# A change to a kernel

A Trainium2 kernel in Tile. Each change is traced through the code before it is run; then its result is given, and at the end why.

## The inputs

From the reference program:

~~~python
kernel_name = 'mk_decoder_preln_d1_seqx_r2_07b9dd'
~~~

The reference program's inputs, by name, type and shape:

~~~text
x: float32 [2, 2048, 512]
ctx_1024: float32 [2, 154, 512]
L0_attn_w_qkv: float32 [512, 1536]
L0_attn_proj_matrix: float32 [16, 32, 128]
L0_attn_w_out: float32 [512, 512]
L0_attn_b_out: float32 [512]
L0_xattn_Wq: float32 [512, 512]
L0_xattn_bq: float32 [512]
L0_xattn_Wk: float32 [512, 512]
L0_xattn_bk: float32 [512]
L0_xattn_Wv: float32 [512, 512]
L0_xattn_bv: float32 [512]
L0_xattn_Wo: float32 [512, 512]
L0_xattn_bo: float32 [512]
L0_ffn_router_w: float32 [512, 8]
L0_ffn_w_gate: float32 [8, 512, 256]
L0_ffn_w_up: float32 [8, 512, 256]
L0_ffn_w_down: float32 [8, 256, 512]
L0_ffn_ws_gate: float32 [512, 512]
L0_ffn_ws_up: float32 [512, 512]
L0_ffn_ws_down: float32 [512, 512]
~~~

## The kernel

This version passes the check below. Parts that the changes do not touch are left out, as marked.

~~~python
import math
from contextlib import ExitStack
import concourse.bass as bass
import concourse.tile as tile
from concourse import mybir
from concourse.masks import make_identity
from concourse._compat import with_exitstack
F32 = mybir.dt.float32
FR = mybir.dt.float32r
AF = mybir.ActivationFunctionType
ALU = mybir.AluOpType
AX = mybir.AxisListType
PSUM = bass.MemoryType.PSUM
DRAM = bass.MemoryType.DRAM
P = 128
D = 512
NC = D // P
H = 16
HD = 32
FEAT = 128
TB = 512
NT = TB // P
E = 8
TOPK = 6
F = 256
NF = F // P
LN_EPS = 1e-5
Z_EPS = 1e-8
LAG = 3
SC = 4
GROUP = 2
@with_exitstack
def decoder_layer(
    ctx: ExitStack,
    tc: tile.TileContext,
    x: bass.AP,
    ctx_t: bass.AP,
    w_qkv: bass.AP,
    proj: bass.AP,
    w_out: bass.AP,
    b_out: bass.AP,
    wq_t: bass.AP,
    wk_t: bass.AP,
    wv_t: bass.AP,
    wo_t: bass.AP,
    bq: bass.AP,
    bk: bass.AP,
    bv: bass.AP,
    bo: bass.AP,
    router_w: bass.AP,
    w_gate: bass.AP,
    w_up: bass.AP,
# ... lines 53 to 58 left out
):
    nc = tc.nc
    tokens = x.shape[0]
    nblk = tokens // TB
    bpb = nblk // batches
    keys = ctx_t.shape[1] // batches
    const = ctx.enter_context(tc.tile_pool(name="const", bufs=1))
    big = ctx.enter_context(tc.tile_pool(name="big", bufs=17))
    work = ctx.enter_context(tc.tile_pool(name="work", bufs=4))
    small = ctx.enter_context(tc.tile_pool(name="small", bufs=4))
    ps = ctx.enter_context(tc.tile_pool(name="ps", bufs=8 - SC, space=PSUM))
    sc = ctx.enter_context(tc.tile_pool(name="sc", bufs=SC, space=PSUM))
    dram = ctx.enter_context(tc.tile_pool(name="dram", bufs=1, space=DRAM))
    summed_up = ctx.enter_context(ExitStack())
    rows = ctx.enter_context(ExitStack())
    rowp = rows.enter_context(tc.tile_pool(name="rowp", bufs=1, side="right"))
    kvp = summed_up.enter_context(tc.tile_pool(name="kvp", bufs=4, side="right"))
    attending = ctx.enter_context(ExitStack())
    early = attending.enter_context(tc.tile_pool(name="early", bufs=5))
    ident = const.tile([P, P], F32, name="ident")
    make_identity(nc, ident)
    power = const.tile([P, 1], F32, name="power")
    nc.gpsimd.memset(power, -0.5)
    ones = const.tile([P, HD], F32, name="ones")
    nc.gpsimd.memset(ones, 1.0)
    def chunked(w):
        return w.rearrange("(c p) n -> p c n", p=P)
    def bank(name):
        return ps.tile([P, 512], F32, tag="ps", name=name)
    def eight(shape, dtype, name):
        return big.tile(shape, dtype, tag="b8", name=name)
    def half(name, dtype=F32):
        return work.tile([P, 512], dtype, tag="kp", name=name, bufs=9)
    def pair_of(name, n=TB):
        return work.tile([P, 2, n], FR, tag="hl", name=name, bufs=4)
    def tile_of(d, b, t):
        at = b * TB + t * P
        return d[at : at + P, :]
    def load_row(d, name):
        row = rowp.tile([P, D], F32, tag="row", name=name)
        nc.sync.dma_start(out=row, in_=d.to_broadcast([P, D]))
        return row
    def low(dst, src, hi, eng=None):
        (eng or nc.vector).tensor_tensor(dst, src, hi.bitcast(F32), ALU.subtract)
    def load_weight(w, name):
        raw = eight([P, NC, w.shape[1]], F32, f"raw_{name}")
        for k in range(NC):
            nc.sync.dma_start(out=raw[:, k], in_=w[k * P : (k + 1) * P, :])
        return [raw[:, k] for k in range(NC)]
    def split_weight(raw, name, busy=False):
        hi = eight([P, NC, D], FR, f"{name}_hi")
        lo = eight([P, NC, D], FR, f"{name}_lo")
        for k in range(NC):
            if isinstance(raw, list):
# ... lines 113 to 115 left out
            if busy:
                nc.gpsimd.tensor_scalar(hi[:, k], part, 1.0, None, ALU.mult)
            else:
                nc.scalar.copy(hi[:, k], part)
            low(lo[:, k], part, hi[:, k], nc.gpsimd if busy or k % 2 else nc.vector)
        return hi, lo
    TERMS = ((0, 0), (1, 0), (0, 1))
    def product(dst, pairs):
        todo = [(a[i], b[j]) for a, b in pairs for i, j in TERMS]
        for n, (a, b) in enumerate(todo):
            nc.tensor.matmul(dst, lhsT=a, rhs=b, start=n == 0, stop=n == len(todo) - 1)
            yield
    def project(dst, w, col, src):
        return product(
            dst,
            [
                (
                    (w[0][:, k, col : col + P], w[1][:, k, col : col + P]),
                    (src[0][:, k, :], src[1][:, k, :]),
                )
                for k in range(NC)
            ],
        )
    def times(dst, src, t, w):
        rows = slice(t * P, (t + 1) * P)
        return product(
            dst,
            [
                ((src[0][:, k, rows], src[1][:, k, rows]), (w[0][:, k, :], w[1][:, k, :]))
                for k in range(w[0].shape[1])
            ],
        )
    class Dense:
        def __init__(self):
            self.waiting = []
            self.timed = []
        def add(self, *parts):
            self.waiting += parts
        def after(self, n, do):
            self.timed.append([n, do])
        def tick(self):
            for timer in self.timed:
                timer[0] -= 1
            due = [t for t in self.timed if t[0] <= 0]
            self.timed = [t for t in self.timed if t[0] > 0]
            for _, do in due:
                do()
        def fill(self, n=None):
            while (self.waiting or self.timed) and (n is None or n > 0):
                if self.waiting:
                    try:
                        next(self.waiting[0])
                    except StopIteration:
                        self.waiting.pop(0)
                        continue
                self.tick()
                n = n and n - 1
        def run(self):
            while self.waiting:
                self.fill(1)
        def until(self, made, key):
            while key not in made:
                self.fill(1)
    dense = Dense()
    class Columns:
        first = True
        def batch(self):
            self.first = True
        def matmul(self, *args, **kw):
            ins = nc.tensor.matmul(*args, **kw)
            tc.keep_in_program_order(ins)
    columns = Columns()
    def fl(k, f):
        return int((k + 1) * f + 1e-6) - int(k * f + 1e-6)
    def normalize(xs, name, xn=None, pinned=False):
        xn = xs if xn is None else xn
        st = small.tile([P, 6], F32, tag="st", name=f"st_{name}")
        mv = small.tile([P, 2], F32, tag="mv", name=f"mv_{name}")
        sd = small.tile([P, 1], F32, tag="sd", name=f"sd_{name}")
        rs = small.tile([P, 1], F32, tag="rs", name=f"rs_{name}")
# ... lines 196 to 204 left out
    def transposed(xn, xt, t, name):
        pt = ps.tile([P, NC, P], F32, tag="ps", name=f"pt_{name}")
        for c in range(NC):
            nc.tensor.transpose(pt[:, c, :], xn[:, c * P : (c + 1) * P], ident)
        rows = slice(t * P, (t + 1) * P)
        nc.scalar.copy(xt[0][:, :, rows], pt)
        low(xt[1][:, :, rows], pt, xt[0][:, :, rows])
    def layernorm(d, b, at, xts, name):
        made = {}
        def values(t):
            if t == 0:
                xts[b] = new_xt(f"{name}{b}")
            made[t] = normalize(load_tile(d, at, t, f"{name}{b}_"), f"{name}{b}_{t}")
            yield from ()
        def turn(t):
            transposed(made.pop(t), xts[b], t, f"{name}{b}_{t}")
            yield
            yield
        return [values(t) for t in range(NT)], [turn(t) for t in range(NT)]
    def new_xt(name):
        return [eight([P, NC, TB], FR, f"{n}_{name}") for n in ("xh", "xl")]
    def load_tile(d, b, t, name):
        xs = work.tile([P, D], F32, tag="xs", name=f"xs{name}{b}_{t}", bufs=5)
        nc.sync.dma_start(out=xs, in_=tile_of(d, b, t))
        return xs
    def stack(dst, d, parts=(0, 1, 0)):
        for r, part in enumerate(parts):
            nc.sync.dma_start(
                out=dst[r * HD : (r + 1) * HD].bitcast(F32),
                in_=d[part].rearrange("(h d) n -> d h n", d=HD),
            )
    def store_pair(d, hl):
        nc.sync.dma_start(out=d.rearrange("r p n -> p r n"), in_=hl.bitcast(F32))
    open_early = [True]
    def out_tile(name, src, dst, row, parts, w):
        if open_early:
            xs = early.tile([P, D], F32, tag="eq", name=f"xr_{name}")
        else:
            xs = work.tile([P, D], F32, tag="xs", name=f"xr_{name}", bufs=5)
        nc.sync.dma_start(out=xs, in_=src)
        nc.gpsimd.tensor_tensor(xs, xs, row, ALU.add)
        po = bank(f"po_{name}")
        yield from product(po, [(part, (w[0][:, c, :], w[1][:, c, :])) for c, part in enumerate(parts)])
        nc.vector.tensor_tensor(xs, xs, po, ALU.add)
        dense.after(8, lambda: nc.sync.dma_start(out=dst, in_=xs))
    x1 = [dram.tile([TB, D], F32, name=f"x1_{b}") for b in range(nblk)]
    x2 = [dram.tile([TB, D], F32, name=f"x2_{b}") for b in range(nblk)]
# ... lines 252 to 259 left out
    raw = wk
    wk = [eight([P, NC, D], FR, f"wk_{i}") for i in ("hi", "lo")]
    for t in range(NT):
        pt = ps.tile([P, NC, P], F32, tag="ps", name=f"pt_a0_{t}")
        for c in range(NC):
            nc.tensor.transpose(pt[:, c, :], xs[t][:, c * P : (c + 1) * P], ident)
        hi, lo = (h[:, :, t * P : (t + 1) * P] for h in xts[0])
        a = nc.scalar.copy(hi, pt)
        b = nc.vector.tensor_tensor(lo, pt, hi.bitcast(F32), ALU.subtract)
        c = nc.scalar.copy(wk[0][:, t], raw[t])
        d = (nc.gpsimd if t % 2 else nc.vector).tensor_tensor(wk[1][:, t], raw[t], wk[0][:, t].bitcast(F32), ALU.subtract)
    praw = eight([3 * HD, H * FEAT], F32, "praw")
    for r in range(3):
        nc.sync.dma_start(out=praw[r * HD : (r + 1) * HD], in_=proj)
    wv = split_weight(wv, "wv")
    pst = eight([3 * HD, H * FEAT], FR, "pst")
    nc.vector.tensor_copy(pst, praw)
    rest = slice(2 * HD, 3 * HD)
    low(pst[rest], praw[rest], pst[rest])
    wq = split_weight(load_weight(w_qkv[:, :D], "wq"), "wq")
    prows = []
    def load_rows():
        raw = half("prow").rearrange("p (c f) -> p c f", c=NC)
        for h in range(4):
            nc.sync.dma_start(
                out=raw[h * HD : (h + 1) * HD],
                in_=proj.rearrange("d (c h f) -> d h c f", c=NC, h=4)[:, h],
            )
        pair = eight([P, 2, NC, FEAT], FR, "prows")
        nc.scalar.copy(pair[:, 0], raw)
        low(pair[:, 1], raw, pair[:, 0], nc.gpsimd)
        prows.append(pair)
    kvs, kszs, pkvs, kaccs, made_kv = [], [], [], [], []
    qd = [[dram.tile([2, P, TB], F32, name=f"qd{b}_{c}") for c in range(NC)] for b in range(nblk)]
    stks, vas, kps = {}, {}, {}
    def to_heads(hl, d, src):
        nc.scalar.copy(hl[:, 0], src)
        low(hl[:, 1], src, hl[:, 0])
        store_pair(d, hl)
    def features(src, name, e=None):
        e = half(f"e_{name}") if e is None else e
        nc.scalar.activation(e, src, AF.Relu, scale=-1.0)
        nc.scalar.activation(e, e, AF.Exp, scale=-1.0)
        nc.vector.scalar_tensor_tensor(e, src, 0.0, e, ALU.max, ALU.add)
        return e
    def key_chunk(b, c):
        pk = bank(f"pk{b}_{c}")
        yield from project(pk, wk, c * P, xts[b])
        kd = dram.tile([2, P, TB], F32, tag=f"kd{c}", name=f"kd{b}_{c}", bufs=2)
        to_heads(pair_of(f"khl{b}_{c}"), kd, pk)
        def read():
            stks[b, c] = eight([3 * HD, 4, TB], FR, f"kst{b}_{c}")
            stack(stks[b, c], kd)
        dense.after(8, read)
    def value_tile(b, t):
        if t == 0:
            vas[b] = eight([P, NT, D], F32, f"va{b}")
        pv = bank(f"pv{b}_{t}")
        yield from times(pv, xts[b], t, wv)
        nc.scalar.copy(vas[b][:, t], pv)
    def query_chunk(b, c):
        pq = bank(f"pq{b}_{c}")
        yield from project(pq, wq, c * P, xts[b])
        to_heads(pair_of(f"qhl{b}_{c}"), qd[b][c], pq)
    def key_features(b, c, t):
        if (b % bpb, c, t) == (0, 0, 0):
            bt = b // bpb
            kaccs.append(eight([P, H * FEAT], F32, f"kacc{bt}"))
            nc.gpsimd.memset(kaccs[bt], 0.0)
        rows = slice(t * P, (t + 1) * P)
        pp = sc.tile([P, 4, FEAT], F32, tag="sc", name=f"pp{b}_{c}_{t}")
        for h in range(4):
            head = slice((4 * c + h) * FEAT, (4 * c + h + 1) * FEAT)
            nc.tensor.matmul(
                pp[:, h], lhsT=stks[b, c][:, h, rows], rhs=pst[:, head], start=True, stop=True
            )
        kp = features(pp.rearrange("p h f -> p (h f)"), f"k{b}_{c}_{t}")
        acc = kaccs[b // bpb][:, c * 512 : (c + 1) * 512]
        nc.gpsimd.tensor_tensor(acc, acc, kp, ALU.add)
        kps[b, c, t] = kp
    def key_values(b, c, t):
        bt = b // bpb
        if len(pkvs) == bt:
            pkvs.append(ps.tile([P, NC, FEAT], F32, tag="ps", name=f"pkv{bt}"))
            made_kv.append(0)
        kp = kps.pop((b, c, t))
        for h in range(4):
            col = (4 * c + h) * HD
            columns.matmul(
# ... lines 349 to 352 left out
                stop=b % bpb == bpb - 1 and t == NT - 1,
                skip_group_check=True,
            )
        made_kv[bt] += 1
        if made_kv[bt] == bpb * NC * NT:
            summary(bt)
    def summary(bt):
        kvt = work.tile([P, NC, FEAT], F32, tag="kp", name=f"kvt{bt}", bufs=9)
        nc.vector.tensor_copy(kvt, pkvs[bt])
        pt = ps.tile([P, NC, P], F32, tag="ps", name=f"ptkv{bt}")
        for c in range(NC):
            nc.tensor.transpose(pt[:, c, :], kvt[:, c, :], ident)
        kvs.append(kvp.tile([P, H, HD], F32, tag="kv", name=f"kv{bt}"))
        nc.vector.tensor_copy(
            kvs[bt].rearrange("p h d -> p (h d)"), pt.rearrange("p c n -> p (c n)")
        )
        ksz = kvp.tile([P, NC, 4, HD], F32, tag="kv", name=f"ksz{bt}")
        nc.gpsimd.memset(ksz, 0.0)
        kszs.append(ksz)
        pks = bank(f"pks{bt}")
        for c in range(NC):
            nc.tensor.matmul(
                pks[c * HD : (c + 1) * HD, :],
                lhsT=ones,
                rhs=kaccs[bt][:, c * 512 : (c + 1) * 512],
                start=True,
                stop=True,
            )
        ks = half(f"ks{bt}")
        nc.vector.tensor_copy(ks, pks)
        dense.fill(0)
        pt = ps.tile([P, 4, P], F32, tag="ps", name=f"ptks{bt}")
        for h in range(4):
            nc.tensor.transpose(pt[:, h, :], ks[:, h * FEAT : (h + 1) * FEAT], ident)
        for c in range(NC):
            nc.vector.tensor_copy(ksz[:, c, :, c : c + 1], pt[:, :, c * HD : c * HD + 1])
    for b in range(nblk):
        ln, tr = layernorm(x, b + 1, b + 1, xts, "a") if b + 1 < nblk else ([], [])
        dense.add(key_chunk(b, 0), value_tile(b, 0), value_tile(b, 1), key_chunk(b, 1))
        dense.add(value_tile(b, 2), *ln[:1], value_tile(b, 3), *ln[1:2], key_chunk(b, 2), *ln[2:3])
        dense.add(*tr[:1], query_chunk(b, 0), *ln[3:], *tr[1:2], key_chunk(b, 3))
        dense.add(*tr[2:3], query_chunk(b, 1), *tr[3:], query_chunk(b, 2), query_chunk(b, 3))
    qsts, qps, pds, nums, numd, zrs, zds, ats = {}, {}, {}, {}, {}, {}, {}, {}
    def load_pair(b, c):
        two = eight([P, 2, 2, TB], FR, f"qh{b}_{c}")
        for i in range(2):
            qsts[b, c + i] = two[:, i]
            nc.sync.dma_start(
                out=two[:, i].bitcast(F32), in_=qd[b][c + i].rearrange("r p n -> p r n")
            )
    def load_queries(b, c):
        qsts[b, c] = eight([3 * HD, 4, TB], FR, f"qst{b}_{c}")
        stack(qsts[b, c], qd[b][c])
    def query_features(b, c, h):
        head = slice((4 * c + h) * FEAT, (4 * c + h + 1) * FEAT)
        pp = sc.tile([P, TB], F32, tag="sc", name=f"pqp{b}_{c}_{h}")
        nc.tensor.matmul(pp, lhsT=pst[:, head], rhs=qsts[b, c][:, h, :], start=True, stop=True)
        e = None
        if b < bpb and h:
            e = early.tile([P, TB], F32, tag="eq", name=f"eq{b}_{c}_{h}")
        qps[b, c, h] = features(pp, f"q{b}_{c}_{h}", e)
    def chunk_features(b, c):
        pps = [sc.tile([P, TB], F32, tag="sc", name=f"pqp{b}_{c}_{h}") for h in range(4)]
        for n, (i, j) in enumerate(TERMS):
            for h in (3, 2, 1, 0):
                rows = slice(h * HD, (h + 1) * HD)
                columns.matmul(
                    pps[h],
                    lhsT=prows[0][rows, i, c, :],
                    rhs=qsts[b, c][rows, j, :],
                    start=n == 0,
                    stop=n == 2,
                    skip_group_check=True,
                )
        for h in range(4):
            qps[b, c, h] = features(pps[h], f"q{b}_{c}_{h}")
    def numerators(b, c):
        if c == 0:
            if b < bpb:
                numd[b] = dram.tile([P, NC, TB], F32, name=f"numd{b}")
            else:
                nums[b] = eight([P, NC, TB], F32, f"num{b}")
        pn = bank(f"pn{b}_{c}")
        for h in (3, 2, 1, 0):
            columns.matmul(
                pn[h * HD : (h + 1) * HD, :],
                lhsT=kvs[b // bpb][:, 4 * c + h, :],
                rhs=qps[b, c, h],
                start=True,
                stop=True,
            )
        if b < bpb:
            num = half(f"num{b}_{c}")
            nc.vector.tensor_copy(num, pn)
            dense.after(8, lambda: nc.sync.dma_start(out=numd[b][:, c], in_=num))
        else:
            nc.vector.tensor_copy(nums[b][:, c], pn)
    def denominators(b, c):
        if c == 0:
            pds[b] = bank(f"pd{b}")
        for h in range(4):
            columns.matmul(
                pds[b][h * HD : (h + 1) * HD, :],
                lhsT=kszs[b // bpb][:, c, h, :],
                rhs=qps.pop((b, c, h)),
                start=c == 0,
                stop=c == NC - 1,
                skip_group_check=True,
            )
        if c == NC - 1:
            reciprocals(b, pds.pop(b))
    def reciprocals(b, pd):
        den = half(f"den{b}")
        nc.vector.tensor_scalar(den, pd, Z_EPS, None, ALU.add)
        dd = dram.tile([4, NC, TB], F32, name=f"dd{b}")
        for h in range(4):
            nc.sync.dma_start(out=dd[h], in_=den[h * HD : h * HD + NC, :])
        z = small.tile([P, H * TB // P], F32, tag="z", name=f"z{b}", bufs=1)
        flat = "h c n -> (h c n)"
        zd = dram.tile([4, NC, TB], F32, name=f"zd{b}")
        def turned():
            nc.sync.dma_start(out=z, in_=dd.rearrange(flat).rearrange("(p n) -> p n", p=P))
        def stored():
            tc.keep_in_program_order(nc.vector.reciprocal(z, z))
            nc.sync.dma_start(out=zd.rearrange(flat).rearrange("(p n) -> p n", p=P), in_=z)
        dense.after(16 if b < nblk - 1 else 10, turned)
        dense.after(60 if b <= bpb else 24 if b < nblk - 1 else 24, stored)
        zds[b] = zd
    def load_numerators(b):
        nums[b] = eight([P, NC, TB], F32, f"num{b}")
        nc.gpsimd.dma_start(out=nums[b], in_=numd[b])
    def load_reciprocals(b, c):
        two = pair_of(f"zr{b}_{c}").bitcast(F32)
        for h in range(4):
            nc.sync.dma_start(
                out=two[h * HD : (h + 1) * HD],
                in_=zds[b][h : h + 1, c : c + 2].to_broadcast([HD, 2, TB]),
            )
        for i in range(2):
            zrs[b, c + i] = two[:, i]
    def attended(b, c):
        if c == 0:
            ats[b] = [eight([P, NC, TB], FR, f"at{b}_{i}") for i in range(2)]
        at = nums[b][:, c]
        nc.gpsimd.tensor_tensor(at, at, zrs.pop((b, c)), ALU.mult)
        nc.scalar.copy(ats[b][0][:, c], at)
        low(ats[b][1][:, c], at, ats[b][0][:, c])
    def attention_out(b, t):
        if not 0 <= b < nblk:
            return
        rows = slice(t * P, (t + 1) * P)
        hi, lo = ats[b]
        parts = [(hi[:, c, rows], lo[:, c, rows]) for c in range(NC)]
        yield from out_tile(f"a{b}_{t}", tile_of(x, b, t), tile_of(x1[b], 0, t), bout, parts, wout)
    def attention_outs(b):
        return [attention_out(b, t) for t in range(NT)]
    scale = 1.0 / math.sqrt(HD)
    heads_rows = 4 * keys
    nj = -(-heads_rows // P)
    pairs = []
    for h in range(4):
        for j in range(nj):
            first, last = max(h * keys, j * P), min((h + 1) * keys, (j + 1) * P)
            if first < last:
                pairs.append((h, j, first - j * P, last - j * P, first - h * keys))
    order = sorted(range(len(pairs)), key=lambda i: ([p[0] for p in pairs[:i]].count(pairs[i][0]), i))
    nkeys = batches * keys
    bq_sb = const.tile([P, NC], F32, name="bq_sb")
    bk_sb = const.tile([P, NC], F32, name="bk_sb")
    nc.sync.dma_start(out=bq_sb, in_=bq)
    nc.sync.dma_start(out=bk_sb, in_=bk)
    ckd = [dram.tile([2, P, nkeys], F32, name=f"ckd{c}") for c in range(NC)]
    vd = [dram.tile([keys, D], F32, name=f"vd{bt}") for bt in range(batches)]
    ct = []
    def context_load():
        craw = eight([P, NC, nkeys], F32, "craw")
        nc.sync.dma_start(out=craw, in_=chunked(ctx_t))
        for i in range(2):
            ct.append(eight([P, NC, nkeys], FR, f"ct{i}"))
        nc.scalar.copy(ct[0], craw)
        low(ct[1], craw, ct[0], nc.gpsimd)
    def context_key(c, w):
        pk = bank(f"xpk{c}")[:, :nkeys]
        yield from project(pk, w, c * P, ct)
        kf = half(f"kf{c}")[:, :nkeys]
        nc.vector.tensor_scalar(kf, pk, bk_sb[:, c : c + 1], scale, ALU.add, ALU.mult)
        hl = pair_of(f"xkhl{c}", nkeys)
        nc.scalar.copy(hl[:, 0], kf)
        low(hl[:, 1], kf, hl[:, 0])
        store_pair(ckd[c], hl)
    def context_value(bt, first, w, row):
        n = min(P, keys - first)
        at = bt * keys + first
        pv = bank(f"xpv{bt}_{first}")
        yield from product(
            pv[:n, :],
            [
                (
                    (ct[0][:, k, at : at + n], ct[1][:, k, at : at + n]),
                    (w[0][:, k, :], w[1][:, k, :]),
                )
# ... lines 554 to 560 left out
    def load_keys(bt, c):
        ksts[bt, c] = res.tile([3 * HD, 4, keys], FR, tag="keys", name=f"xkst{bt}_{c}", bufs=4)
        for r, part in enumerate((0, 0, 1)):
            nc.gpsimd.dma_start(
                out=ksts[bt, c][r * HD : (r + 1) * HD].bitcast(F32),
                in_=ckd[c][part].rearrange("(h d) n -> d h n", d=HD)[
                    :, :, bt * keys : (bt + 1) * keys
                ],
            )
    def load_values(bt):
        vbd = vbp.tile([P, NC, len(pairs), HD], F32, tag="vbd", name=f"vbd{bt}")
        nc.gpsimd.memset(vbd, 0.0)
        for i, (h, _, r0, r1, key) in enumerate(pairs):
            nc.sync.dma_start(
                out=vbd[r0:r1, :, i, :],
                in_=vd[bt][key : key + r1 - r0].rearrange("k (c h d) -> k c h d", c=NC, h=4)[
                    :, :, h, :
                ],
            )
        vbds[bt] = vbd
    qts, xsts, es, atts, cxs = {}, {}, {}, {}, {}
    def cross_query(b, c):
        if b >= nblk:
            return
        pq = bank(f"xpq{b}_{c}")
        yield from project(pq, xwq, c * P, qts[b])
        hl = pair_of(f"xhl{b}_{c}")
        bias = bq_sb[:, c : c + 1]
        nc.scalar.activation(hl[:, 0], pq, AF.Identity, bias=bias)
# ... lines 590 to 592 left out
        d = dram.tile([2, P, TB], F32, tag=f"xqd{c}", name=f"xqd{b}_{c}", bufs=2)
        store_pair(d, hl)
        def read():
            xsts[b, c] = eight([3 * HD, 4, TB], FR, f"xst{b}_{c}")
            stack(xsts[b, c], d)
        dense.after(18, read)
    def scores(b, c, t):
        name = f"{b}_{c}_{t}"
        bt = b // bpb
        nb = small.tile([P, 4], F32, tag="nb", name=f"nb{name}")
        sm = small.tile([P, 4], F32, tag="sm", name=f"sm{name}")
        e = work.tile([P, 4, keys], F32, tag="kp", name=f"xe{name}", bufs=9)
        for g in range(2):
            two = slice(2 * g, 2 * g + 2)
            psc = sc.tile([P, 2, keys], F32, tag="sc", name=f"psc{name}_{g}")
            for i in range(2):
                h = 2 * g + i
                nc.tensor.matmul(
                    psc[:, i],
                    lhsT=xsts[b, c][:, h, t * P : (t + 1) * P],
                    rhs=ksts[bt, c][:, h, :],
                    start=True,
                    stop=True,
                )
            nc.vector.tensor_reduce(nb[:, two], psc, AX.X, ALU.max, negate=True)
            for i in range(2):
                h = 2 * g + i
# ... lines 620 to 623 left out
        nc.vector.reciprocal(sm, sm)
        nc.gpsimd.tensor_tensor(e, e, sm.unsqueeze(2).to_broadcast([P, 4, keys]), ALU.mult)
        es[b, c, t] = e.rearrange("p h k -> p (h k)")
    def turn(b, c, t):
        whole = nj - 1
        left = heads_rows - whole * P
        if t == 0:
            atts[b, c] = (
                eight([P, whole, TB], F32, f"att{b}_{c}"),
                half(f"rest{b}_{c}"),
                ps.tile([P, NT, P], F32, tag="ps", name=f"tail{b}_{c}"),
            )
        e = es.pop((b, c, t))
        att, rest, tail = atts[b, c]
        pt = ps.tile([P, whole, P], F32, tag="ps", name=f"xpt{b}_{c}_{t}")
        for j in range(whole):
            nc.tensor.transpose(pt[:, j, :], e[:, j * P : (j + 1) * P], ident)
        nc.tensor.transpose(tail[:left, t, :], e[:, whole * P :], ident)
        dst = att[:, :, t * P : (t + 1) * P]
        if t == NT - 1:
            nc.scalar.copy(dst, pt)
            nc.scalar.copy(rest[:left], tail[:left].rearrange("p t n -> p (t n)"))
        else:
            nc.vector.tensor_copy(dst, pt)
    def values(b, c):
        if c == 0:
            cxs[b] = [eight([P, NC, TB], FR, f"cx{b}_{i}") for i in range(2)]
        att, rest, _ = atts.pop((b, c))
        pc = bank(f"pc{b}_{c}")
# ... lines 653 to 668 left out
    def cross_out(b, t):
        if b < 0:
            return
        hi, lo = cxs[b]
        rows = slice(t * P, (t + 1) * P)
        parts = [(hi[:, c, rows], lo[:, c, rows]) for c in range(NC)]
        yield from out_tile(f"x{b}_{t}", tile_of(x1[b], 0, t), tile_of(x2[b], 0, t), bor, parts, xwo)
# ... lines 676 to 679 left out
    rw = const.tile([P, NC, HD], F32, name="rw")
    nc.gpsimd.memset(rw, 0.0)
    nc.sync.dma_start(out=rw[:, :, :E], in_=chunked(router_w))
    before = const.tile([P, E, E], F32, name="before")
# ... lines 684 to 694 left out
    xn2 = {b: dram.tile([TB, D], F32, name=f"xn2_{b}") for b in range(GROUP, nblk)}
    def expert_ahead(b):
        made = {}
        def values(t):
            if b < GROUP:
                made[t] = normalize(load_tile(x2[b], 0, t, f"f{b}_"), f"f{b}_{t}")
            else:
                made[t] = load_tile(xn2[b], 0, t, f"f{b}_")
            yield from ()
        def turn(t):
            if t == 0:
                raws[b] = eight([P, NC, TB], F32, f"xt{b}")
            pt = sc.tile([P, NC, P], F32, tag="sc", name=f"ptf{b}_{t}")
            xn = made.pop(t)
            for c in range(NC):
                nc.tensor.transpose(pt[:, c, :], xn[:, c * P : (c + 1) * P], ident)
            nc.scalar.copy(raws[b][:, :, t * P : (t + 1) * P], pt)
            yield
            yield
            if t == NT - 1 and b > 1 and b % GROUP == GROUP - 1:
                dense.after(16, lambda: route(b - b % GROUP))
        return [values(t) for t in range(NT)], [turn(t) for t in range(NT)]
    def normalize_ahead(b, t):
        xs = normalize(load_tile(x2[b], 0, t, f"n{b}_"), f"n{b}_{t}")
        dense.after(8, lambda: nc.sync.dma_start(out=tile_of(xn2[b], 0, t), in_=xs))
        yield from ()
    def route(b):
        ls = []
        for j in range(GROUP):
            pl = sc.tile([P, TB], F32, tag="sc", name=f"pl{b + j}")
# ... lines 725 to 736 left out
    def turn_scores(b, ls):
        lg = little("lg", b)
        for j in range(GROUP):
            pr = sc.tile([P, NT, NC, HD], F32, tag="sc", name=f"pr{b + j}")
# ... lines 741 to 750 left out
        m = small.tile([P, GROUP * NT], F32, tag="m", name=f"m{b}", bufs=1)
# ... lines 752 to 757 left out
    def little(tag, b):
        return small.tile(wide, F32, tag=tag, name=f"{tag}{b}", bufs=1)
    def rank(b, s, m):
        two = small.tile(wide, F32, tag="gates", bufs=2, name=f"gates{b}")
# ... lines 762 to 768 left out
        both = pair_of(f"gteq{b}").bitcast(F32)
        both = both.rearrange("p i (t e j) -> p i t e j", e=E, j=E)
# ... lines 771 to 775 left out
        def chosen():
            nc.vector.tensor_reduce(rk, gt, AX.X, ALU.add)
            nc.vector.scalar_tensor_tensor(two, rk, float(TOPK), s, ALU.is_lt, ALU.mult)
            for j in range(GROUP):
                gates[b + j] = two[:, j * NT : (j + 1) * NT]
                if b >= GROUP:
                    dense.after(14 + 14 * j, lambda at=b + j: store_gates(at))
        dense.after(14, chosen)
    gated = {g: dram.tile([E, GROUP, TB], F32, name=f"gated{g}") for g in range(GROUP, nblk, GROUP)}
    def store_gates(b):
        pgt = sc.tile([P, NT, P], F32, tag="sc", name=f"pgt{b}")
        for t in range(NT):
            nc.tensor.transpose(pgt[:E, t, :], gates[b][:, t, :], ident)
        gt = half(f"gt{b}")
        nc.scalar.copy(gt[:E], pgt[:E].rearrange("e t n -> e (t n)"))
        g = b - b % GROUP
        nc.sync.dma_start(out=gated[g][:, b - g, :], in_=gt[:E])
# ... lines 793 to 795 left out
    NP = 7
    KH = NC // 2
    quarter = [P, 2, KH, P]
    DH = D // 2
    LAST = len(todo3) - 1
    wdl = dram.tile([P, 2, NF, D], F32, name="wdl")
    ORDER = (0, 1, 5, 6, 2, 3, 4)
    wds = [dram.tile([P, NP, 2, DH], F32, name=f"wds{u}") for u in range(len(units))]
    wqs = [
        [dram.tile([P, 2, 2, 2, KH, P], F32, name=f"wqs{u}_{j}") for j in range(4)]
# ... lines 806 to 809 left out
    def load_unit(n):
        if n >= len(units):
            return
        g, up, dn, _ = units[n]
# ... lines 814 to 816 left out
        if n:
            rawd = late.tile([P, NF, D], F32, tag="rd", name=f"rd{n}", bufs=1)
# ... lines 819 to 822 left out
    def summed(a, b, op, name, shape, eager):
        s = half(name)
        s = s.rearrange("p (g k n) -> p g k n", g=2, k=KH) if len(shape) == 4 else s
        if eager:
            nc.vector.tensor_tensor(s, a, b, op)
        else:
            held(nc.gpsimd.tensor_tensor(s, a, b, op))
        return s
# ... lines 831 to 873 left out
            def store():
                for s, (h, f) in ((0, (0, 0)), (1, (0, 1)), (4, (1, 1))):
                    nc.sync.dma_start(
                        out=wds[u][:, ORDER.index(s)],
                        in_=wd[:, :, f, h * DH : (h + 1) * DH].bitcast(F32),
                    )
# ... lines 880 to 886 left out
        one, two = (half(f"ds{n}_{i}").rearrange("p (s n) -> p s n", s=2) for i in range(2))
        def total(dst, x, y, op):
            nc.gpsimd.tensor_tensor(dst, x, y, op)
# ... lines 890 to 897 left out
        def store():
            for i in range(2):
                at = 2 + 2 * i
                nc.sync.dma_start(out=wds[n][:, at : at + 2], in_=pair[:, i].bitcast(F32))
# ... lines 902 to 905 left out
        def less(dst, a, b):
            if g:
                held(nc.gpsimd.tensor_tensor(dst, a, b, ALU.subtract))
            else:
                nc.vector.tensor_tensor(dst, a, b, ALU.subtract)
# ... lines 911 to 969 left out
    def activated(n, i, f, dst, gate, up):
        nc.scalar.activation(dst, gate, AF.Silu)
        nc.vector.tensor_tensor(dst, dst, up, ALU.mult)
        if len(units) <= n < LAST:
            hidden(n, i, f, dst)
            return
        pair = pair_of(f"hp{n}_{i}_{f}")
        nc.scalar.copy(pair[:, 0], dst)
        low(pair[:, 1], dst, pair[:, 0], nc.gpsimd if i else nc.vector)
        hts[n, i, f] = pair[:, 0], pair[:, 1]
    hraw, hops, grows, dops, sumaccs = {}, {}, {}, {}, {}
    def load_gates(n):
        if len(units) <= n < len(todo3) and units[todo3[n][1]][3] is not None:
            group, e = todo3[n]
            grows[n] = []
            for j in range(GROUP):
                row = work.tile([P, TB], F32, tag="xs", name=f"gr{n}_{j}", bufs=5)
                nc.sync.dma_start(
                    out=row, in_=gated[group[0]][e : e + 1, j, :].to_broadcast([P, TB])
                )
                grows[n].append(row)
    def split(dst, src, eng):
        nc.scalar.copy(dst[0], src)
        low(dst[1], src, dst[0], eng)
    def hidden(n, i, f, h):
# ... lines 995 to 1008 left out
        eng[3].tensor_tensor(b21, b21, b22, ALU.subtract)
        one = eight([P, 2, 2, TB], FR, f"ht{n}_0")
        two = eight([P, 2, TB], FR, f"ht{n}_1")
        three = pair_of(f"ht{n}_2")
        for s, p, src in ((5, one[:, 0], b11), (2, one[:, 1], b22), (3, two, b12), (4, three, b21)):
            hops[n, s] = p[:, 0], p[:, 1]
            split(hops[n, s], src, nc.gpsimd if s in [2, 3, 4] else nc.vector)
    def load_down(n, half):
        if n == LAST:
            wdown[n] = eight([P, 2, NF, D], FR, f"wd{n}")
            nc.sync.dma_start(out=wdown[n].bitcast(F32), in_=wdl)
            return
        d = eight([P, 4 - half, 2, DH], FR, f"wdo{n}_{half}")
        nc.sync.dma_start(
            out=d.bitcast(F32), in_=wds[todo3[n][1]][:, 4 * half : min(NP, 4 * half + 4)]
        )
        for k in range(4 - half):
            dops[n, ORDER[4 * half + k]] = d[:, k]
    def down_products(n):
# ... lines 1028 to 1030 left out
        def part(s):
            if s == 0 and u == 0:
                for j in range(2):
                    sumaccs[g, j] = late.tile([P, 2, 2, TB], F32, tag="acc", name=f"sum{g}_{j}", bufs=2)
                sumaccs[g] = late.tile([P, 2, TB], F32, tag="rd", name=f"sum{g}", bufs=1)
            w, t = dops.pop((n, s)), hops.pop((n, s))
            new = s in (0, 5, 2)
            for i in range(2):
                if new:
                    banks[i] = sc.tile([P, TB], F32, tag="sc", name=f"pf{n}_{s}_{i}")
                for m, (p, q) in enumerate(TERMS):
                    nc.tensor.matmul(
                        banks[i],
                        lhsT=w[:, p, i * P : (i + 1) * P],
                        rhs=t[q],
                        start=new and m == 0,
                        stop=m == len(TERMS) - 1,
                        skip_group_check=True,
                    )
                    yield
# ... lines 1051 to 1058 left out
                }[s][:, i]
                if u == 0 and s not in (2, 3):
                    nc.scalar.copy(dst, banks[i])
                else:
                    nc.vector.tensor_tensor(dst, dst, banks[i], ALU.add)
# ... lines 1064 to 1067 left out
    def finished(g, j):
        b = g + j
        xb = []
        def part(t):
            if t == 0:
                xb.append(eight([P, NT, D], F32, f"xo{b}"))
                nc.sync.dma_start(out=xb[0], in_=x2[b].rearrange("(t p) d -> p t d", p=P))
            pt = sc.tile([P, NC, P], F32, tag="sc", name=f"pto{b}_{t}")
            for c in range(NC):
                nc.tensor.transpose(
                    pt[:, c, :], sumaccs[g, j][:, c // 2, c % 2, t * P : (t + 1) * P], ident
                )
            yield
# ... lines 1081 to 1088 left out
    def load_accs(group):
        for b in group:
            accs[b] = late.tile([P, NT, D], F32, tag="acc", name=f"acc{b}", bufs=2)
            for t in range(NT):
                nc.sync.dma_start(out=accs[b][:, t, :], in_=tile_of(x2[b], 0, t))
        yield from ()
    def down(n, i):
# ... lines 1096 to 1098 left out
        wd = wdown[n]
        pairs = [hts.pop((n, i, f)) for f in range(NF)]
        for t in range(NT):
            rows = slice(t * P, (t + 1) * P)
            pf = sc.tile([P, D], F32, tag="sc", name=f"pf{u}_{b}_{t}")
            yield from product(
                pf,
                [
                    ((s[0][:, rows], s[1][:, rows]), (wd[:, 0, f, :], wd[:, 1, f, :]))
                    for f, s in enumerate(pairs)
                ],
# ... lines 1110 to 1113 left out
            else:
                nc.vector.scalar_tensor_tensor(
                    acc, pf, gates[b][:, t, e : e + 1], acc, ALU.mult, ALU.add
                )
            if u == len(units) - 1:
# ... lines 1119 to 1123 left out
    def query_step(m):
        at, h = divmod(m, 4)
        if at < bpb * NC:
            if h == 0 and at + 1 < bpb * NC:
                load_queries(*chunks[at + 1])
            query_features(*chunks[at], h)
    def sums_step(m):
        columns.batch()
        ready = len(todo) if m >= (nblk - bpb) * per - shift else len(todo) - LAG + 1
        for i in reversed(range(ready)):
            key_values(*todo.pop(i))
        at, h = divmod(m, 4)
        if m >= 0 and at and h == 3:
            numerators(*chunks[at - 1])
            denominators(*chunks[at - 1])
    for n in range(nblk * per):
        b, c, t = n // per, n // NT % NC, n % NT
        dense.fill(58 if n == 0 else fl(n, 9.25) if n < 32 else fl(n, 9.5))
        if (b, c, t) == (nblk - 1, 0, 0):
            context_load()
        if (b, c, t) == (nblk - 1, 1, 0):
            xwk = split_weight(wk_t, "xwk")
            dense.add(*(context_key(i, xwk) for i in range(NC)))
        if (b, c, t) == (nblk - 1, 2, 0):
            xwv = split_weight(wv_t, "xwv")
            bvr = half("bvr")
            nc.sync.dma_start(out=bvr, in_=bv.to_broadcast([P, D]))
            for bt in range(batches):
                dense.add(*(context_value(bt, at, xwv, bvr) for at in range(0, keys, P)))
        if (b, c, t) == (nblk - 1, 3, 0):
            load_rows()
            load_numerators(0)
            load_reciprocals(0, 0)
            bout = load_row(b_out, "bout")
        dense.until(stks, (b, c))
        key_features(b, c, t)
        todo.append((b, c, t))
        m = n - bpb * per - shift
        if m == -4:
            load_queries(0, 0)
        if m >= 0:
            query_step(m)
        if n % 2 and len(todo) > LAG:
            sums_step(m)
    for m in range((nblk - bpb) * per - shift, (nblk - bpb) * per + NT):
        dense.fill(5)
        query_step(m)
        if m % 2:
            sums_step(m)
        if m % 4 == 2 and m < (nblk - bpb) * per:
            load_pair(bpb, 0)
        if m % 4 == 3 and m >= (nblk - bpb) * per:
            load_pair(bpb, 2)
            chunk_features(bpb, 0)
    wout = split_weight(w_out, "wout")
    steps = chunks[bpb * NC :]
    ahead = {n if n < 11 else n + 1 if n < 13 else n + 2: ((n - 1) // 2, (n - 1) % 2 * 2) for n in range(1, 15)}
    for n in range(len(steps) + 1):
        if n < len(steps):
            b, c = steps[n]
            if n % 2 and n + 3 < len(steps):
                load_pair(*steps[n + 3])
        if n + 1 in ahead:
            load_reciprocals(*ahead[n + 1])
        if n == 7:
            ln, tr = layernorm(x1[0], 0, 0, qts, "x")
            dense.add(*ln[:3])
            ln = ln[3:]
        if n == 8:
            dense.add(*tr[:1], *ln, *tr[1:])
        if n == 11:
            dense.add(*(cross_query(0, i) for i in range(NC)))
        for i in range(2):
            dense.fill(fl(2 * n + i, 13 if n < 12 else 14))
            if n in ahead:
                attended(ahead[n][0], ahead[n][1] + i)
                if ahead[n][1] and i:
                    whole = ahead[n][0]
                    if whole < nblk - 2:
                        dense.add(*attention_outs(whole))
                    if whole + 1 < bpb:
                        load_numerators(whole + 1)
            if i and n:
                columns.batch()
                numerators(*steps[n - 1])
                denominators(*steps[n - 1])
            if i and n + 1 < len(steps):
                chunk_features(*steps[n + 1])
        if n == 10:
            xwq = split_weight(wq_t, "xwq")
        if n == 11:
            open_early.clear()
            attending.close()
            res = attending.enter_context(tc.tile_pool(name="res", bufs=1))
            for i in range(NC):
                load_keys(0, i)
    summed_up.close()
    vbp = attending.enter_context(tc.tile_pool(name="vbp", bufs=1, side="right"))
    steps = [(b, c, t) for b in range(nblk) for c in range(NC) for t in range(NT)]
    for n in range(len(steps) + LAG + 1):
        if n < len(steps):
            b, c, t = steps[n]
            k = NT * c + t
            dense.until(xsts, (b, c))
            scores(b, c, t)
            if b == 0:
                if k == 0:
                    load_values(0)
                if k in (NC - 1 + 0, NC + 1 + 0):
                    load_reciprocals(nblk - 1, k - 0 - NC + 1)
                if NC + 0 <= k < 2 * NC + 0:
                    attended(nblk - 1, k - NC - 0)
                if k == 8:
                    bor = load_row(bo, "bor")
                    xwo = split_weight(wo_t, "xwo")
            if b == 0 and k == 0:
                ln, tr = layernorm(x1[1], 1, 0, qts, "x")
                outs = [[attention_out(nblk - i, t) for t in range(NT)] for i in (2, 1)]
                new = [cross_query(1, i) for i in range(NC)]
                kinds = {"L": ln, "a": outs[0], "T": tr, "b": outs[1], "q": new}
                dense.add(*(kinds[x].pop(0) for x in "LLLaTLTaTTaaqbqbqbqb"))
            if k == LAG + 0 and b:
                outs = [cross_out(b - 1, i) for i in range(NT)]
                new = [cross_query(b + 1, i) for i in range(NC)]
                if b + 1 < nblk:
                    ln, tr = layernorm(x1[b + 1], b + 1, 0, qts, "x")
                    kinds = {"L": ln, "o": outs, "T": tr, "q": new}
                    dense.add(*(kinds[x].pop(0) for x in "LLLoTLTTToqoqoqq"))
                else:
                    dense.add(outs[0], tr[0], ln[3], outs[1], *tr[1:])
            if b == nblk - 1 and k == 1:
# ... lines 1255 to 1275 left out
    def routed(b):
        route(b)
        yield from ()
# ... lines 1279 to 1282 left out
    attending.close()
    rows.close()
    late = ctx.enter_context(tc.tile_pool(name="late", bufs=2))
    uses = []
    for n in range(len(units), len(todo3) + 1):
        before_it = n - 1 >= len(units)
        if n < len(todo3):
            uses.append((n, "w", 0))
        if before_it:
            uses.append((n, "d", 0))
        if n < len(todo3):
            uses += [(n, "w", 1), (n, "w", 2)]
        if before_it and n <= LAST:
            uses.append((n, "d", 1))
        if n < len(todo3):
            uses.append((n, "w", 3))
    loaded = [0]
    def load_until(n, kind, j, more):
        if (n, kind, j) not in uses:
            return
        upto = min(uses.index((n, kind, j)) + 1 + more, len(uses))
        while loaded[0] < upto:
            m, k, i = uses[loaded[0]]
            loaded[0] += 1
            if k == "w":
                yield from prepare(m, i)
            else:
                load_down(m - 1, i)
        yield from ()
    places = [{p: k for k, p in enumerate(ps)} for ps in ((1,3,5,7,8,9,10), (1, 2, 3, 4, 5, 6, 7))]
    MORE = 3
    for n, (group, u) in enumerate(todo3):
        early_group = n < len(units)
        g = group[0]
        more = group[-1] + 1 < nblk
        ahead = [[], []]
        if u == len(units) - 2 and more:
            ahead = [expert_ahead(b) for b in range(group[-1] + 1, group[-1] + 3)]
        parts = products(n) if n else ready
        downs = [[] for _ in range(NP)]
# ... lines 1323 to 1332 left out
        for s, part in enumerate(parts):
            if not early_group:
                if s % 2 == 0:
                    dense.add(load_until(n, "w", s // 2, MORE))
            if n or s > 2:
                dense.add(part)
            if not early_group:
                if s in (0, 4):
                    dense.add(load_until(n, "d", s // 4, MORE))
# ... lines 1342 to 1344 left out
            if u == 0 and n and NP + s in places[n == len(units)]:
                dense.add(tokens_part(g, places[n == len(units)][NP + s]))
            if not n and s == 0:
                dense.add(prepare(0, 2), *(tokens_part(0, i) for i in (4, 5, 6)), prepare(0, 3))
            if not n and s == 5:
                dense.add(down_sums(0))
            if s == 1 and n and n <= len(units):
                dense.add(down(n - 1, 1))
            if s == 1 and not n:
                dense.add(load_accs(group))
            at = u - 1 if s == 3 else NT + 2 if s == 6 and u == 5 else -1
            at += s == 3 and u > 6
            if more and 0 <= at < GROUP * NT and u < len(units) - 2:
                dense.add(normalize_ahead(group[-1] + 1 + at // NT, at % NT))
            if ahead[0]:
                (ln, tr), (ln2, tr2) = ahead
                todo = (ln, [], tr[:2], tr[2:] + ln2, [], tr2[:2], tr2[2:])
                dense.add(*todo[s])
# ... lines 1363 to 1368 left out
        if early_group:
            dense.add(down(n, 0))
        if not n:
            load_unit(1)
        dense.run()
# ... lines 1374 to 1399 left out
):
# ... lines 1401 to 1403 left out
    def arr(a):
        return np.ascontiguousarray(np.asarray(a))
    def transposed(a):
        return np.ascontiguousarray(np.asarray(a).T)
# ... lines 1408 to 1434 left out
    for name, a in given.items():
        arrays[f"in_{name}"] = a
        aps[name] = nc.dram_tensor(f"in_{name}", a.shape, F32, kind="ExternalInput").ap()
    out = nc.dram_tensor("out_0", (batches * seq, d), F32, kind="ExternalOutput").ap()
# ... lines 1439 to 1443 left out
~~~

## The check

Each version is built for the chip and then run in the instruction-level simulator with its race detector on. The run must end, and the outputs must be finite and agree with the reference within bounds. A version can fail by a data race, a semaphore race, a deadlock, NaN or inf, wrong values, a read of memory that it has not written, or a refusal by the build. The simulator fills memory that was never written with NaN and refuses most reads of bytes that still belong to an earlier tile. Tile gives a tile its slot at its first write; tiles of one tag take their slots in the order in which the code first writes them, while other ready work may be reordered; a deadlock over slots is found when the kernel is built.

## Change 1, to the kernel above

~~~diff
--- before.py
+++ after.py
@@ -28,6 +28,7 @@
 Z_EPS = 1e-8
 LAG = 3
 SC = 4
+SPREAD = 3
 GROUP = 2
 @with_exitstack
 def decoder_layer(
@@ -392,7 +393,7 @@
         dense.add(value_tile(b, 2), *ln[:1], value_tile(b, 3), *ln[1:2], key_chunk(b, 2), *ln[2:3])
         dense.add(*tr[:1], query_chunk(b, 0), *ln[3:], *tr[1:2], key_chunk(b, 3))
         dense.add(*tr[2:3], query_chunk(b, 1), *tr[3:], query_chunk(b, 2), query_chunk(b, 3))
-    qsts, qps, pds, nums, numd, zrs, zds, ats = {}, {}, {}, {}, {}, {}, {}, {}
+    qsts, qps, pds, nums, numd, zds, ats = {}, {}, {}, {}, {}, {}, {}
     def load_pair(b, c):
         two = eight([P, 2, 2, TB], FR, f"qh{b}_{c}")
         for i in range(2):
@@ -467,36 +468,60 @@
         dd = dram.tile([4, NC, TB], F32, name=f"dd{b}")
         for h in range(4):
             nc.sync.dma_start(out=dd[h], in_=den[h * HD : h * HD + NC, :])
-        z = small.tile([P, H * TB // P], F32, tag="z", name=f"z{b}", bufs=1)
+        zhl = small.tile([P, 2, H * TB // P], FR, tag="z", name=f"z{b}", bufs=1)
+        z = zhl[:, 1].bitcast(F32)
         flat = "h c n -> (h c n)"
-        zd = dram.tile([4, NC, TB], F32, name=f"zd{b}")
+        zd = dram.tile([2, 4, NC, TB], F32, name=f"zd{b}")
         def turned():
             nc.sync.dma_start(out=z, in_=dd.rearrange(flat).rearrange("(p n) -> p n", p=P))
         def stored():
             tc.keep_in_program_order(nc.vector.reciprocal(z, z))
-            nc.sync.dma_start(out=zd.rearrange(flat).rearrange("(p n) -> p n", p=P), in_=z)
-        dense.after(16 if b < nblk - 1 else 10, turned)
-        dense.after(60 if b <= bpb else 24 if b < nblk - 1 else 24, stored)
+            nc.scalar.copy(zhl[:, 0], z)
+            low(zhl[:, 1], z, zhl[:, 0])
+            nc.sync.dma_start(
+                out=zd.rearrange("r h c n -> r (h c n)").rearrange("r (p n) -> p r n", p=P),
+                in_=zhl.bitcast(F32),
+            )
+        dense.after(10, turned)
+        dense.after(26 if b < nblk - 1 else 24, stored)
         zds[b] = zd
     def load_numerators(b):
         nums[b] = eight([P, NC, TB], F32, f"num{b}")
         nc.gpsimd.dma_start(out=nums[b], in_=numd[b])
-    def load_reciprocals(b, c):
-        two = pair_of(f"zr{b}_{c}").bitcast(F32)
-        for h in range(4):
-            nc.sync.dma_start(
-                out=two[h * HD : (h + 1) * HD],
-                in_=zds[b][h : h + 1, c : c + 2].to_broadcast([HD, 2, TB]),
-            )
-        for i in range(2):
-            zrs[b, c + i] = two[:, i]
+    spread = []
+    def spread_setup():
+        both = eight([P, 1 + SPREAD, TB], FR, "spread")
+        nc.gpsimd.memset(both.bitcast(F32), 0.0)
+        rows = [
+            ident[: 2 * H, r * H : (r + 1) * H]
+            .rearrange("p (h c) -> p c h", h=4)
+            .unsqueeze(3)
+            .to_broadcast([2 * H, NC, 4, HD])
+            for r in range(2)
+        ]
+        to = both[: 2 * H, 0].rearrange("p (c h d) -> p c h d", c=NC, h=4)
+        nc.vector.tensor_tensor(to, *rows, ALU.add)
+        spread.append(both)
+    def load_reciprocals(b):
+        nc.sync.dma_start(
+            out=spread[0][: 2 * H, 1 + b % SPREAD].bitcast(F32),
+            in_=zds[b].rearrange("r h c n -> (r h c) n"),
+        )
     def attended(b, c):
         if c == 0:
             ats[b] = [eight([P, NC, TB], FR, f"at{b}_{i}") for i in range(2)]
+        pz = bank(f"pz{b}_{c}") if b == nblk - 1 else sc.tile([P, TB], F32, tag="sc", name=f"pz{b}_{c}")
+        nc.tensor.matmul(
+            pz,
+            lhsT=spread[0][:, 0, c * P : (c + 1) * P],
+            rhs=spread[0][:, 1 + b % SPREAD],
+            start=True,
+            stop=True,
+        )
         at = nums[b][:, c]
-        nc.gpsimd.tensor_tensor(at, at, zrs.pop((b, c)), ALU.mult)
+        nc.vector.tensor_tensor(at, at, pz, ALU.mult)
         nc.scalar.copy(ats[b][0][:, c], at)
-        low(ats[b][1][:, c], at, ats[b][0][:, c])
+        low(ats[b][1][:, c], at, ats[b][0][:, c], nc.gpsimd)
     def attention_out(b, t):
         if not 0 <= b < nblk:
             return
@@ -1153,7 +1178,10 @@
         if (b, c, t) == (nblk - 1, 3, 0):
             load_rows()
             load_numerators(0)
-            load_reciprocals(0, 0)
+            load_numerators(1)
+            spread_setup()
+            load_reciprocals(0)
+            load_reciprocals(1)
             bout = load_row(b_out, "bout")
         dense.until(stks, (b, c))
         key_features(b, c, t)
@@ -1183,8 +1211,8 @@
             b, c = steps[n]
             if n % 2 and n + 3 < len(steps):
                 load_pair(*steps[n + 3])
-        if n + 1 in ahead:
-            load_reciprocals(*ahead[n + 1])
+        if n + 1 in ahead and not ahead[n + 1][1] and ahead[n + 1][0] > 1:
+            load_reciprocals(ahead[n + 1][0])
         if n == 7:
             ln, tr = layernorm(x1[0], 0, 0, qts, "x")
             dense.add(*ln[:3])
@@ -1201,8 +1229,8 @@
                     whole = ahead[n][0]
                     if whole < nblk - 2:
                         dense.add(*attention_outs(whole))
-                    if whole + 1 < bpb:
-                        load_numerators(whole + 1)
+                    if whole + 2 < bpb:
+                        load_numerators(whole + 2)
             if i and n:
                 columns.batch()
                 numerators(*steps[n - 1])
@@ -1229,8 +1257,8 @@
             if b == 0:
                 if k == 0:
                     load_values(0)
-                if k in (NC - 1 + 0, NC + 1 + 0):
-                    load_reciprocals(nblk - 1, k - 0 - NC + 1)
+                if k == NC - 1:
+                    load_reciprocals(nblk - 1)
                 if NC + 0 <= k < 2 * NC + 0:
                     attended(nblk - 1, k - NC - 0)
                 if k == 8:
~~~

### Trace

1. The diff, hunk by hunk.
- `SPREAD = 3` is new; `zrs` is dropped.
- `reciprocals`: tag "z" becomes `zhl`, FR `[P, 2, 64]`, `bufs=1`; `z` is its second half viewed as F32. `zd` becomes `[2, 4, NC, TB]`. `stored` gains a ScalarE copy and a `low`. The timers become 10 and 26 (24 for the last block).
- `spread_setup`: a "b8" tile `both` `[P, 4, TB]` FR, a GpSimd memset, one VectorE add from two views of `ident`.
- `load_reciprocals(b)`: one DMA of 32 rows into `both[:32, 1 + b % 3]`.
- `attended`: a matmul into `pz` (tag "sc", or "ps" for the last block); the multiply moves to VectorE, `low` to GpSimd.
- At `(nblk - 1, 3, 0)`: `load_numerators(1)`, `spread_setup()`, `load_reciprocals(0)` and `(1)`.
- Later loops: reciprocals loaded once per block, numerators two blocks ahead.

2. Sizes. `ahead` maps n = 1..14 to blocks 0..6, and the cross loop attends block `nblk - 1`, so nblk = 8. `n // NT % NC` gives per = 16. `for m in range(..., (nblk - bpb) * per + NT)` must feed `bpb * NC` chunks of 4 steps, which fits bpb = 4. `shift` is defined in lines left out.

3. Do `zds[1]` and `numd[1]` exist at n = 7·16 + 12 = 124? There m = 60 − shift. Block 1's last denominators run at `at` = 8, h = 3, m = 35, and `stored` follows 26 ticks later at about 9.5 ticks a step, near m = 38. Block 0's run at m = 19. The tail loop's `m % 4 == 2 and m < 64` test implies a small shift, so m = 60 − shift lies well past 38. The four `numd[1]` stores (`after(8)`) are traced by then too.

4. The single "z" slot. `turned` writes `zhl` at +10, `stored` ends its use at +26. The next block's `turned` comes 16 steps later in the first loop. In the second loop it comes four n later, at 26 ticks per n, about 104 ticks. The slot is released before the next first write.

5. Are the two halves written before the store? `turned` writes half 1, and `reciprocal(z, z)` rewrites it. `nc.scalar.copy(zhl[:, 0], z)` writes half 0. `low(zhl[:, 1], z, zhl[:, 0])` overwrites half 1 at exactly the addresses it reads, after the copy has read them. Both halves, 64 columns on 128 partitions, are then stored. Source and destination of both DMAs are F32 views, so no cast runs on the Sync queue.

6. Layout. The store maps `zhl[p, r, n]` to flat index 64p + n of `zd[r]`, the same mapping by which `dd` was read. The load puts row r·16 + h·4 + c at that partition, 512 contiguous elements each.

7. The selector. `ident[:32, r*16 + h*4 + c]` is 1 where p = r·16 + h·4 + c. The sum over r gives `to[p, c, h, d]` = 1 for the high row and the low row of (h, c). Column c·128 + h·32 + d of `both[:, 0]` is what `lhsT[:, c*P:(c+1)*P]` slices. For c = 2, h = 1, rows 6 and 22 are picked, and partitions 32..63 of `pz` get hi + lo of z[1, 2]. `pn[h * HD : (h + 1) * HD]` uses the same partitions, so the product matches the old broadcast. Both SBUF inputs and the output start at partition 0, with three free dims, one of step 0.

8. The contraction runs over 128 partitions. Are rows 32..127 defined? `nc.gpsimd.memset(both.bitcast(F32), 0.0)` covers the whole tile before the add and the DMAs, so those rows give 0·0. The matmul has K = 128, M = 128, N = 512, one bank, `start=True`, FR on both sides.

9. Does an FR matmul operand written through an F32 view pass the build? The DMA form is how `stack` and `load_pair` feed `qsts` (`out=two[:, i].bitcast(F32)`), with bits already rounded by an FR write. Here they are rounded by the FR writes of step 5. The memset through an F32 view leaves zeros, and the selector entries come from an FR-typed write. The Trainium skill does not say whether the builder checks the writer's dtype for a memset; this remains open.

10. Engines. `pz` is PSUM, and the multiply now runs on VectorE with one PSUM input, within the limit that the Trainium skill, "PSUM — Partial Sum Buffer", states. The GpSimd `low` reads `at` and `ats`, both SBUF.

11. Slot reuse in `both`, column 1 + b % 3. Keys of `ahead`: blocks 0..4 at n = (1,2), (3,4), (5,6), (7,8), (9,10); block 5 at 12, 13; block 6 at 15, 16. Loads run at n = 4, 6, 8, 11, 14 for blocks 2..6. Block 3 overwrites block 0's column at n = 6, after n = 2. Block 4 overwrites block 1's at n = 8, block 5 block 2's at n = 11, block 6 block 3's at n = 14. Block 7 overwrites block 4's in the cross loop. Every overwrite is traced after the last read.

12. Is each `zd` stored before its load? Block 4's denominators end at n = 4, load at n = 8. Block 5 ends at n = 8, i = 1; `stored` fires in the second fill of n = 9 (13 + 13), load at n = 11. Block 6 ends at n = 12, stored during n = 13 (28 ticks), load at n = 14. Block 7 ends at n = 16 with 24 ticks, load at k = 3; the old code had the same 24 and k = 3 for its first load, and the fills between are in lines left out. Blocks 2 and 3 end before this loop or in its tail, four or more n ahead.

13. Numerators. `load_numerators(whole + 2)` runs at n = 2 for block 2 and n = 4 for block 3; `whole = 2` gives 4, not below bpb. First reads are at n = 5 and 7.

14. "sc" slots. `chunk_features` takes all 4, at i = 1 after `attended`. Those four are freed by `features`, traced at once. `pz` is freed by the multiply traced right after it, which waits only on `nums`, written earlier. Apart from the four of one `chunk_features` call, no "sc" tile waits on a later one. For block 7, `bank` holds a "ps" slot for two instructions beside `tail`, `pt` and one dense bank; its reader needs nothing traced later.

15. "b8" slots, 17. `both` is 4·512·4 = 8192 B, equal to `[P, NC, TB]`, so the slot size holds. It stays live from n = 124 to k = 7 of the cross loop, and one numerator tile is live earlier: two more. At n = 127: pst, kacc, va, stks, qst, ct 2, xwv 2, prows, nums 2, both make about 13 by trace, and `qst`, `ct`, `xwv` and `stks` free as queued work ends. Around n = 10..11 the count is wout 2, xwq 2, prows, both, qh 2, nums 2–3, ats 2–4, qts 2, xst up to 4, near 17. The exact peak depends on fill timing and lines left out, so a slot cycle is possible but not shown.

16. Weighing. Indices, values, initial writes and engine rules close in steps 3–13. The riskiest new access is the matmul's read of `spread[0]` over all 128 partitions, closed by the memset of `both`. Open are the "b8" pressure of step 15 (a deadlock at build) and the dtype question of step 9, neither certain. The forecast is a pass.

Verdict before the run: it passes the check (chance of passing: 62 in 100).

### Result

The version passed the check.

## Why change 1 passed

A near version produced NaN or inf:

~~~text
NonfiniteError: zd6_6547 has 32768 nan elements, 100%
~~~

From that version to this one (the hunks that bear on the fault; 5 others are left out):

~~~diff
--- before.py
+++ after.py
@@ -468,34 +469,58 @@
         for h in range(4):
             nc.sync.dma_start(out=dd[h], in_=den[h * HD : h * HD + NC, :])
-        z = small.tile([P, H * TB // P], F32, tag="z", name=f"z{b}", bufs=1)
+        zhl = small.tile([P, 2, H * TB // P], FR, tag="z", name=f"z{b}", bufs=1)
+        z = zhl[:, 1].bitcast(F32)
         flat = "h c n -> (h c n)"
-        zd = dram.tile([4, NC, TB], F32, name=f"zd{b}")
+        zd = dram.tile([2, 4, NC, TB], F32, name=f"zd{b}")
         def turned():
             nc.sync.dma_start(out=z, in_=dd.rearrange(flat).rearrange("(p n) -> p n", p=P))
         def stored():
             tc.keep_in_program_order(nc.vector.reciprocal(z, z))
-            nc.sync.dma_start(out=zd.rearrange(flat).rearrange("(p n) -> p n", p=P), in_=z)
-        dense.after(16 if b < nblk - 1 else 10, turned)
-        dense.after(50 if b <= bpb else 24 if b < nblk - 1 else 24, stored)
+            nc.scalar.copy(zhl[:, 0], z)
+            low(zhl[:, 1], z, zhl[:, 0])
+            nc.sync.dma_start(
+                out=zd.rearrange("r h c n -> r (h c n)").rearrange("r (p n) -> p r n", p=P),
+                in_=zhl.bitcast(F32),
+            )
+        dense.after(10, turned)
+        dense.after(26 if b < nblk - 1 else 24, stored)
         zds[b] = zd
     def load_numerators(b):
         nums[b] = eight([P, NC, TB], F32, f"num{b}")
         nc.gpsimd.dma_start(out=nums[b], in_=numd[b])
-    def load_reciprocals(b, c):
-        two = pair_of(f"zr{b}_{c}").bitcast(F32)
-        for h in range(4):
-            nc.sync.dma_start(
-                out=two[h * HD : (h + 1) * HD],
-                in_=zds[b][h : h + 1, c : c + 2].to_broadcast([HD, 2, TB]),
-            )
-        for i in range(2):
-            zrs[b, c + i] = two[:, i]
+    spread = []
+    def spread_setup():
+        both = eight([P, 1 + SPREAD, TB], FR, "spread")
+        nc.gpsimd.memset(both.bitcast(F32), 0.0)
+        rows = [
+            ident[: 2 * H, r * H : (r + 1) * H]
+            .rearrange("p (h c) -> p c h", h=4)
+            .unsqueeze(3)
+            .to_broadcast([2 * H, NC, 4, HD])
+            for r in range(2)
+        ]
+        to = both[: 2 * H, 0].rearrange("p (c h d) -> p c h d", c=NC, h=4)
+        nc.vector.tensor_tensor(to, *rows, ALU.add)
+        spread.append(both)
+    def load_reciprocals(b):
+        nc.sync.dma_start(
+            out=spread[0][: 2 * H, 1 + b % SPREAD].bitcast(F32),
+            in_=zds[b].rearrange("r h c n -> (r h c) n"),
+        )
     def attended(b, c):
         if c == 0:
             ats[b] = [eight([P, NC, TB], FR, f"at{b}_{i}") for i in range(2)]
+        pz = bank(f"pz{b}_{c}") if b == nblk - 1 else sc.tile([P, TB], F32, tag="sc", name=f"pz{b}_{c}")
+        nc.tensor.matmul(
+            pz,
+            lhsT=spread[0][:, 0, c * P : (c + 1) * P],
+            rhs=spread[0][:, 1 + b % SPREAD],
+            start=True,
+            stop=True,
+        )
         at = nums[b][:, c]
-        nc.gpsimd.tensor_tensor(at, at, zrs.pop((b, c)), ALU.mult)
+        nc.vector.tensor_tensor(at, at, pz, ALU.mult)
         nc.scalar.copy(ats[b][0][:, c], at)
-        low(ats[b][1][:, c], at, ats[b][0][:, c])
+        low(ats[b][1][:, c], at, ats[b][0][:, c], nc.gpsimd)
     def attention_out(b, t):
         if not 0 <= b < nblk:
@@ -1183,8 +1212,6 @@
             if n % 2 and n + 3 < len(steps):
                 load_pair(*steps[n + 3])
-        if n == 0:
-            load_reciprocals(*ahead[1])
-        if n + 2 in ahead:
-            load_reciprocals(*ahead[n + 2])
+        if n + 1 in ahead and not ahead[n + 1][1] and ahead[n + 1][0] > 1:
+            load_reciprocals(ahead[n + 1][0])
         if n == 7:
             ln, tr = layernorm(x1[0], 0, 0, qts, "x")
~~~

The tightest place that the printed lines let one count is the order in which `zd6` is stored and loaded. The rule has two parts: `stored` is traced only when its timer runs out, and Tile orders a read only after writes traced before it.

Block 6's last `denominators` runs at n = 12, i = 1, and arms `dense.after(26 if b < nblk - 1 else 24, stored)`. Its first `ahead` key is 15, so `if n + 1 in ahead and not ahead[n + 1][1] and ahead[n + 1][0] > 1` loads at n = 14. The two fills of n = 13 give 14 + 14 = 28 ticks, 2 more than needed. The kernel before the change was protected by the same `n + 1 in ahead`, with a timer of 24.

The near version had `if n + 2 in ahead: load_reciprocals(*ahead[n + 2])`. That loads block 6 at the top of n = 13, with no fill since the timer was armed, so the read precedes `stored` and meets unwritten DRAM, which the simulator fills with NaN. The message names `zd6` at 100%, and 32768 matches that version's `to_broadcast([HD, 2, TB])`, 32·2·512. Blocks 4 and 5 escaped there, with 52 ticks against 50 and 26 against 24. On a chip that load would likely read stale bytes (not run).

The trace in hindsight. Step 12 decided it: "Block 6 ends at n = 12, stored during n = 13 (28 ticks), load at n = 14" recounts correctly. Step 16 ranked the memset-covered matmul read as riskiest, while the 2-tick margin on `zd6` was the tighter place.

Steps 2 and 3 inferred `per` and a small `shift` without their definitions. Step 12's block 7 case rested on left-out fills and on the old code's timing. Step 15 left its peak uncounted.

The result settles both open doubts for the check: the build found no "b8" slot cycle (step 15) and accepted the memset through an F32 view (step 9). The chip is not run.

To carry over. When a store is deferred by a `dense.after` timer and a change moves either the timer or the load that reads it, count the fill ticks between arming and load for every block, especially where the schedule's keys are irregular.
